# A change to a kernel

A Trainium2 kernel in Tile for eight cores. Each change is traced through the code before it is run; then its result is given, and at the end why.

## The reference

~~~python
import numpy as np
import jax
import jax.numpy as jnp
def _softmax(x, axis=-1):
    return jax.nn.softmax(x, axis=axis)
def _gelu(x):
    return jax.nn.gelu(x, approximate=True)
def _silu(x):
    return jax.nn.silu(x)
def _sigmoid(x):
    return jax.nn.sigmoid(x)
def _layernorm(x, axis=-1, eps=1e-05):
    m = jnp.mean(x, axis=axis, keepdims=True)
    v = jnp.var(x, axis=axis, keepdims=True)
    return (x - m) / jnp.sqrt(v + eps)
def _scatter_add(tgt, idx, src, axis=0):
    return tgt.at[idx].add(src)
def _segment_sum(src, seg, n):
    return jax.ops.segment_sum(src, seg, n)
kernel_name = 'mk_seq_postln_d1_jaxref_r4_0efc3c'
def setup_float32(seed: int=0):
    np.random.seed(seed)
    _w = jnp.asarray
    def _L0_attn_setup():
        import jax, jax.numpy as jnp
        import numpy as np
        key = jax.random.key(0)
        ks = jax.random.split(key, 6)
        B, T, D, N = (8, 1024, 256, 16)
        s = 0.02
        return {'x': jax.random.normal(ks[0], (B, T, D), jnp.float32), 'Wd': jax.random.normal(ks[1], (D, D), jnp.float32) * s, 'bd': jnp.zeros((D,), jnp.float32), 'Wb': jax.random.normal(ks[2], (D, N), jnp.float32) * s, 'bb': jnp.zeros((N,), jnp.float32), 'Wc': jax.random.normal(ks[3], (D, N), jnp.float32) * s, 'bc': jnp.zeros((N,), jnp.float32), 'Wo': jax.random.normal(ks[4], (D, D), jnp.float32) * s, 'bo': jnp.zeros((D,), jnp.float32), 'A': jax.random.normal(ks[5], (D, N), jnp.float32) * 0.01}
    _L0_attn_in = _L0_attn_setup()
    def _L0_ffn_setup():
        import jax, jax.numpy as jnp
        import numpy as np
        B, S, H, I, E = (2, 1024, 256, 128, 8)
        key = jax.random.key(0)
        ks = jax.random.split(key, 5)
        scale_h = 1.0 / np.sqrt(H)
        scale_i = 1.0 / np.sqrt(I)
        return {'hidden_states': jax.random.normal(ks[0], (B, S, H), dtype=jnp.float32), 'gate_w': jax.random.normal(ks[1], (E, H), dtype=jnp.float32) * scale_h, 'w_gate': jax.random.normal(ks[2], (E, I, H), dtype=jnp.float32) * scale_h, 'w_up': jax.random.normal(ks[3], (E, I, H), dtype=jnp.float32) * scale_h, 'w_down': jax.random.normal(ks[4], (E, H, I), dtype=jnp.float32) * scale_i}
    _L0_ffn_in = _L0_ffn_setup()
    _d = {'L0_attn_x': _L0_attn_in['x'], 'L0_attn_Wd': _L0_attn_in['Wd'], 'L0_attn_bd': _L0_attn_in['bd'], 'L0_attn_Wb': _L0_attn_in['Wb'], 'L0_attn_bb': _L0_attn_in['bb'], 'L0_attn_Wc': _L0_attn_in['Wc'], 'L0_attn_bc': _L0_attn_in['bc'], 'L0_attn_Wo': _L0_attn_in['Wo'], 'L0_attn_bo': _L0_attn_in['bo'], 'L0_attn_A': _L0_attn_in['A'], 'L0_ffn_gate_w': _L0_ffn_in['gate_w'], 'L0_ffn_w_gate': _L0_ffn_in['w_gate'], 'L0_ffn_w_up': _L0_ffn_in['w_up'], 'L0_ffn_w_down': _L0_ffn_in['w_down']}
    _x0 = _d['L0_attn_x']
    _d['L0_attn_x'] = jax.random.normal(jax.random.fold_in(jax.random.key(0), 1), (4, 1024, 256), dtype=_x0.dtype)
    del _x0
    return _d
def reference_float32(L0_attn_x, L0_attn_Wd, L0_attn_bd, L0_attn_Wb, L0_attn_bb, L0_attn_Wc, L0_attn_bc, L0_attn_Wo, L0_attn_bo, L0_attn_A, L0_ffn_gate_w, L0_ffn_w_gate, L0_ffn_w_up, L0_ffn_w_down):
    def _L0_attn_ref(x, Wd, bd, Wb, bb, Wc, bc, Wo, bo, A):
        import jax, jax.numpy as jnp
        import numpy as np
        delta = jax.nn.softplus(x @ Wd + bd)
        dbar = jnp.mean(delta, axis=-1, keepdims=True)
        Bt = x @ Wb + bb
        Ct = x @ Wc + bc
        sA = jax.nn.sigmoid(jnp.mean(A, axis=0))
        a = 1.0 - dbar
        b = dbar * Bt * sA
        def step(h, ab):
            at, bt = ab
            h = h * at + bt
            return (h, h)
        h0 = jnp.zeros((x.shape[0], A.shape[1]), x.dtype)
        _, hs = jax.lax.scan(step, h0, (jnp.swapaxes(a, 0, 1), jnp.swapaxes(b, 0, 1)))
        hs = jnp.swapaxes(hs, 0, 1)
        y = jnp.sum(hs * Ct, axis=-1, keepdims=True) * x
        return y @ Wo + bo
    def _L0_ffn_ref(hidden_states, gate_w, w_gate, w_up, w_down):
        import jax, jax.numpy as jnp
        import numpy as np
        B, S, H, I, E = (2, 1024, 256, 128, 8)
        b, s, h = hidden_states.shape
        x = hidden_states.reshape(-1, h)
        logits = x @ gate_w.T
        top_v = jnp.max(logits, axis=-1)
        sel = jnp.argmax(logits, axis=-1)
        rw = jax.nn.sigmoid(top_v)
        out = jnp.zeros_like(x)
        n_exp = gate_w.shape[0]
        for e in range(n_exp):
            mask = (sel == e).astype(x.dtype)
            xs = x * (rw * mask)[:, None]
            g = xs @ w_gate[e].T
            u = xs @ w_up[e].T
            out = out + u * jax.nn.silu(g) @ w_down[e].T
        return out.reshape(b, s, h)
    x = L0_attn_x
    x = _layernorm(x + _L0_attn_ref(x, L0_attn_Wd, L0_attn_bd, L0_attn_Wb, L0_attn_bb, L0_attn_Wc, L0_attn_bc, L0_attn_Wo, L0_attn_bo, L0_attn_A), axis=-1)
    x = _layernorm(x + _L0_ffn_ref(x, L0_ffn_gate_w, L0_ffn_w_gate, L0_ffn_w_up, L0_ffn_w_down), axis=-1)
    return x
_drawn_inputs = setup_float32
def setup_float32(seed=0):
    import zlib
    import numpy as np
    out = dict(_drawn_inputs(seed))
    spreads = {'L0_attn_bd': (0.0, 0.1),
     'L0_attn_bb': (0.0, 0.1),
     'L0_attn_bc': (0.0, 0.1),
     'L0_attn_bo': (0.0, 0.1)}
    factors = {}
    for name, (base, spread) in spreads.items():
        noise = np.random.default_rng([zlib.crc32(name.encode()), seed]).standard_normal(out[name].shape)
        drawn = base * np.exp(spread * noise) if base else spread * noise
        out[name] = jnp.asarray(drawn.astype(out[name].dtype))
    for name, factor in factors.items():
        out[name] = (out[name] * factor).astype(out[name].dtype)
    return out
def setup_inputs():
    return {k: jnp.asarray(v).astype(jnp.bfloat16) for k, v in setup_float32(0).items()}
def reference(**inputs):
    out = reference_float32(**{k: v.astype(jnp.float32) for k, v in inputs.items()})
    return jax.tree.map(lambda v: v.astype(jnp.bfloat16), out)
~~~

## The kernel

This version passes the check below.

~~~python
import math
from concourse import bass, mybir
from concourse.masks import make_identity
from concourse.libnrt import logical_to_physical_core_id, get_dma_mask_from_physical, PhysicalAddress
BF = mybir.dt.bfloat16
F32 = mybir.dt.float32
U32 = mybir.dt.uint32
ACT = mybir.ActivationFunctionType
OP = mybir.AluOpType
AX = mybir.AxisListType
ET = mybir.EngineType
T = 512
D = 256
N = 16
E = 8
I = 128
EPS = 1e-5
BIG = 1e30
def input_shard_spec():
    return {"L0_attn_x": (("core_a", "core_b"), None, None)}
def kernel(tc, ins, outs):
    nc = tc.nc
    out = outs[0]
    x = ins["L0_attn_x"]
    Wd, bd = ins["L0_attn_Wd"], ins["L0_attn_bd"]
    Wb, bb = ins["L0_attn_Wb"], ins["L0_attn_bb"]
    Wc, bc = ins["L0_attn_Wc"], ins["L0_attn_bc"]
    Wo, bo, A = ins["L0_attn_Wo"], ins["L0_attn_bo"], ins["L0_attn_A"]
    gw = ins["L0_ffn_gate_w"]
    w_gate, w_up, w_down = ins["L0_ffn_w_gate"], ins["L0_ffn_w_up"], ins["L0_ffn_w_down"]
    def mm(o, l, r, start=True, stop=True):
        nc.tensor.matmul(o, l, r, start=start, stop=stop)
    V, S, G = nc.vector, nc.scalar, nc.gpsimd
    row = lambda h: h[:].rearrange("(a d) -> a d", a=1)
    kp = lambda h: h[:, :].rearrange("(k p) d -> p k d", p=128)
    with tc.sbuf_pool(name="sb", bufs=1) as sb, tc.psum_pool(name="ps", bufs=1) as ps:
        def st(shape, dt, name):
            return sb.tile(shape, dt, name=name)
        bank = [ps.tile([128, 512], F32, name=f"bank{i}") for i in range(8)]
        xT = st([128, 2, 2 * T], BF, "xT")
        WoT = st([128, 2, D], BF, "WoT")
        x_tok = st([128, 4, D], BF, "x_tok")
        wgT = st([128, 2, E * I], BF, "wgT")
        wuT = st([128, 2, E * I], BF, "wuT")
        wdT = st([128, E * D], BF, "wdT")
        Wd_sb = st([128, 2, D], BF, "Wd_sb")
        Wo_sb = st([128, 2, D], BF, "Wo_sb")
        Wb_sb = st([128, 2, N], BF, "Wb_sb")
        A_sb = st([128, 2, N], BF, "A_sb")
        gw_sb = st([E, D], BF, "gw_sb")
        rbd = st([1, D], BF, "rbd")
        rbb = st([1, N], BF, "rbb")
        boB = st([128, D], BF, "boB")
        bcB = st([128, N], BF, "bcB")
        Wsm = st([128, 2, 32], BF, "Wsm")
        with tc.manual_schedule(engines={ET.PE, ET.DVE, ET.Activation, ET.Pool, ET.SP}):
            H = T // 2
            nc.sync.dma_start_transpose(out=xT[:, :, 0:T], in_=x[0][0:T])
            nc.scalar.dma_start(out=Wd_sb[:], in_=kp(Wd))
            nc.sync.dma_start_transpose(out=xT[:, :, T:2 * T], in_=x[0][T:2 * T])
            nc.scalar.dma_start(out=Wo_sb[:], in_=kp(Wo))
            nc.sync.dma_start_transpose(out=WoT[:], in_=Wo[:, :])
            pid = nc.sync.partition_id()
            nc.sync.dma_start(out=x_tok[:], in_=x[0][bass.ds((pid % 2) * T, T)].rearrange("(c p) d -> p c d", p=128))
            nc.sync.dma_start_transpose(out=wgT[:], in_=w_gate[:, :, :].rearrange("e i h -> (e i) h"))
            nc.sync.dma_start_transpose(out=wuT[:], in_=w_up[:, :, :].rearrange("e i h -> (e i) h"))
            nc.sync.dma_start_transpose(out=wdT[:].rearrange("p (o r) -> p o r", o=1), in_=w_down[:, :, :].rearrange("e h i -> (e h) i"))
            nc.gpsimd.dma_start(out=rbd[:], in_=row(bd))
            nc.gpsimd.dma_start(out=gw_sb[:], in_=gw[:, :])
            nc.gpsimd.dma_start(out=Wb_sb[:], in_=kp(Wb))
            nc.gpsimd.dma_start(out=rbb[:], in_=row(bb))
            identF = st([128, 128], F32, "identF")
            make_identity(nc, identF[:])
            nc.gpsimd.dma_start(out=A_sb[:], in_=kp(A))
            nc.gpsimd.dma_start(out=boB[:], in_=row(bo).to_broadcast([128, D]))
            nc.gpsimd.dma_start(out=Wsm[:, :, 0:N], in_=kp(Wc))
            nc.gpsimd.dma_start(out=bcB[:], in_=row(bc).to_broadcast([128, N]))
            warm = st([128, 256], F32, "warm")
            V.memset(warm[:], 0.0)
            tiny = st([128, 1], F32, "tiny")
            V.memset(tiny[:], 0.0)
            tiny2 = st([128, 2], F32, "tiny2")
            S.activation(tiny2[:, 0:1], tiny[:], ACT.Softplus)
            one = st([1, T], BF, "one")
            V.memset(one[:], 1.0)
            negD = st([128, N], BF, "negD")
            V.memset(negD[:], -1.0 / D)
            mhalf = st([128, 4], F32, "mhalf")
            V.memset(mhalf[:], -0.5)
            econ = st([N, 1], F32, "econ")
            V.memset(econ[:], math.e)
            warmb = warm[:].bitcast(BF)
            for i in range(6):
                mm(bank[7][:, :], warmb[:, 0:128], warmb[:, :])
            flagsrc = st([N, 2], F32, "flagsrc")
            V.memset(flagsrc[:, 0:1], 0.0)
            V.memset(flagsrc[:, 1:2], 1.0)
            iota8 = st([128, E], F32, "iota8")
            for e in range(E):
                V.memset(iota8[:, e:e + 1], float(e))
            vp = nc.vector.partition_id()
            flag = st([N, 1], F32, "flag")
            V.tensor_copy(flag[:], flagsrc[:, bass.ds(vp % 2, 1)])
            vown = (vp % 2) * T
            bB1, bB2 = bank[6], bank[7]
            pb, sm = bank[5], bank[1]
            bdT = st([128, 2], F32, "bdT")
            bbT = st([N, 1], F32, "bbT")
            for k in range(2):
                mm(bB1[:, k:k + 1], rbd[:, k * 128:(k + 1) * 128], one[:, 0:1])
            V.tensor_copy(bdT[:], bB1[:, 0:2])
            gsum = st([E, 1], F32, "gsum")
            gmean = st([E, 1], F32, "gmean")
            gwc = st([E, D], F32, "gwc")
            V.tensor_reduce(gsum[:], gw_sb[:], AX.X, OP.add)
            V.tensor_scalar(gmean[:], gsum[:], 1.0 / D, None, op0=OP.mult)
            ident = st([128, 128], BF, "ident")
            V.tensor_copy(ident[:], identF[:])
            V.tensor_scalar(gwc[:], gw_sb[:], gmean[:], None, op0=OP.subtract)
            sp0 = st([128, 2, T], BF, "sp0")
            sp1 = st([128, 2, T], BF, "sp1")
            def delta(banks, toks):
                for k in range(2):
                    for j in range(2):
                        mm(banks[k][:, :], Wd_sb[:, j, k * 128:(k + 1) * 128], xT[:, j, toks], j == 0, j == 1)
            def soft(bk, sp, k, sl):
                S.activation(sp[:, k, sl], bk[:, sl], ACT.Softplus, bias=bdT[:, k:k + 1], scale=1.0)
            def asum(dst, sp, off, n):
                mm(dst, one[:, 0:N], one[:, 0:n], True, False)
                for k in range(2):
                    mm(dst, negD[:, :], sp[:, k, off], False, k == 1)
            delta(bank[0:2], slice(0, T))
            for hh in range(2):
                for k in range(2):
                    soft(bank[k], sp0, k, slice(hh * H, hh * H + H))
            mm(bB2[0:N, 0:1], rbb[:, :], one[:, 0:1])
            V.tensor_scalar(bbT[:], bB2[0:N, 0:1], -1.0, None, op0=OP.mult)
            for j in range(2):
                mm(bB1[0:N, :], Wb_sb[:, j, :], xT[:, j, 0:T], j == 0, j == 1)
            nB = st([N, 2, T], F32, "nB")
            V.tensor_scalar(nB[:, 0, :], bB1[0:N, :], -1.0, bbT[:], op0=OP.mult, op1=OP.add)
            delta(bank[2:4], slice(T, 2 * T))
            for k in range(2):
                soft(bank[2 + k], sp1, k, slice(0, T))
            a0, a1, a2 = bank[4][0:N, 0:H], bank[0][0:N, 0:H], bank[4][0:N, :]
            asum(a0, sp0, slice(0, H), H)
            for k in range(2):
                nc.tensor.transpose(pb[:, 16 + k * 8:24 + k * 8], gwc[:, k * 128:(k + 1) * 128], identF[0:E, 0:E])
            for k in range(2):
                mm(pb[:, 48 + k:49 + k], boB[0:1, k * 128:(k + 1) * 128], one[:, 0:1])
            for k in range(2):
                mm(pb[0:N, 64:65], A_sb[:, k, :], negD[:, 0:1], k == 0, k == 1)
            for j in range(2):
                mm(bB2[0:N, :], Wb_sb[:, j, :], xT[:, j, T:2 * T], j == 0, j == 1)
            asum(a1, sp0, slice(H, T), H)
            S.activation(nB[:, 1, 0:128], bB2[0:N, 0:128], ACT.Identity, bias=bbT[:], scale=-1.0)
            S.activation(nB[:, 1, 128:T], bB2[0:N, 128:T], ACT.Identity, bias=bbT[:], scale=-1.0)
            S.activation(tiny2[:, 1:2], tiny[:], ACT.Silu)
            h1 = st([N, T], F32, "h1")
            h2 = st([N, T], F32, "h2")
            b1 = st([N, T], F32, "b1")
            b2 = st([N, T], F32, "b2")
            ownT = st([128, 2, T], BF, "ownT")
            If = st([N, 2, N], F32, "If")
            sA = st([N, 1], F32, "sA")
            nmA = st([N, 1], F32, "nmA")
            eA = st([N, 1], F32, "eA")
            eA1 = st([N, 1], F32, "eA1")
            Wlo = st([128, 2, 16], BF, "Wlo")
            boT = st([128, 2], BF, "boT")
            bog = st([128, E], F32, "bog")
            ghi = Wsm[:, :, 16:24]
            pg = pb[:, 16:32].rearrange("p (k e) -> p k e", k=2)
            pw = pb[:, 32:48].rearrange("p (k e) -> p k e", k=2)
            V.scalar_tensor_tensor(b1[:, 0:H], a0, -1.0, nB[:, 0, 0:H], op0=OP.add, op1=OP.mult)
            V.tensor_copy(ghi, pg)
            V.tensor_tensor_scan(h1[:, 0:H], a0, b1[:, 0:H], 0.0, OP.mult, OP.add)
            V.tensor_tensor(Wlo[:, :, 0:8], pg, ghi, op=OP.subtract)
            V.tensor_copy(boT[:], pb[:, 48:50])
            V.tensor_copy(nmA[:], pb[0:N, 64:65])
            V.scalar_tensor_tensor(b1[:, H:T], a1, -1.0, nB[:, 0, H:T], op0=OP.add, op1=OP.mult)
            V.tensor_copy(ownT[:], xT[:, :, bass.ds(vown, T)])
            V.tensor_tensor_scan(h1[:, H:T], a1, b1[:, H:T], h1[:, H - 1:H], OP.mult, OP.add)
            G.tensor_tensor(eA[:], econ[:], nmA[:], op=OP.pow)
            for d in range(2):
                n = 0
                for o in range(2):
                    for r in (Wsm[:, o, 16:24], Wlo[:, o, 0:8]):
                        mm(pb[:, 32 + d * 8:40 + d * 8], WoT[:, o, d * 128:(d + 1) * 128], r, n == 0, n == 3)
                        n += 1
            n = 0
            for k in range(2):
                for r in (Wsm[:, k, 16:24], Wlo[:, k, 0:8]):
                    mm(pb[:, 56:64], boT[:, k:k + 1].to_broadcast([128, 128]), r, n == 0, n == 3)
                    n += 1
            V.tensor_copy(Wsm[:, :, 24:32], pw)
            V.tensor_copy(bog[:], pb[:, 56:64])
            V.tensor_tensor(Wlo[:, :, 8:16], pw, Wsm[:, :, 24:32], op=OP.subtract)
            V.tensor_scalar(eA1[:], eA[:], 1.0, None, op0=OP.add)
            V.reciprocal(sA[:], eA1[:])
            asum(a2, sp1, slice(0, T), T)
            zv = lambda c: bank[2 + c // 2][:, (c % 2) * 256:(c % 2 + 1) * 256]
            def zmm(c):
                for j in range(2):
                    mm(zv(c), ownT[:, j, c * 128:(c + 1) * 128], Wo_sb[:, j, :], j == 0, j == 1)
            zmm(0)
            zmm(1)
            for c in range(4):
                for j in range(2):
                    l = ownT[:, j, c * 128:(c + 1) * 128]
                    mm(sm[:, c * 32:(c + 1) * 32], l, Wsm[:, j, :], j == 0, False)
                    mm(sm[:, c * 32 + 16:c * 32 + 32], l, Wlo[:, j, :], False, j == 1)
            zmm(2)
            zmm(3)
            def scan2(t0, t1, mid=()):
                tk = slice(t0, t1)
                V.scalar_tensor_tensor(b2[:, tk], a2[:, tk], -1.0, nB[:, 1, tk], op0=OP.add, op1=OP.mult)
                for f in mid:
                    f()
                init = h1[:, T - 1:T] if t0 == 0 else h2[:, t0 - 1:t0]
                V.tensor_tensor_scan(h2[:, tk], a2[:, tk], b2[:, tk], init, OP.mult, OP.add)
            def mk_if():
                V.tensor_scalar(If[:, 1, :], identF[0:N, 0:N], flag[:], sA[:], op0=OP.mult, op1=OP.mult)
            scan2(0, 128, [mk_if])
            V.scalar_tensor_tensor(If[:, 0, :], identF[0:N, 0:N], sA[:], If[:, 1, :], op0=OP.mult, op1=OP.subtract)
            sms = st([128, 4, 32], F32, "sms")
            V.tensor_copy(sms[:], sm[:, 0:128].rearrange("p (c f) -> p c f", c=4))
            Cb = st([128, 4, N], F32, "Cb")
            lx = st([128, 4, E], F32, "lx")
            def bcast(ap, n):
                return ap.unsqueeze(1).to_broadcast([128, 4, n])
            V.tensor_tensor(Cb[:], sms[:, :, 0:N], bcast(bcB[:], N), op=OP.add)
            xb = st([128, 4, D], F32, "xb")
            for c in range(4):
                G.tensor_tensor(xb[:, c, :], x_tok[:, c, :], boB[:], op=OP.add)
            hps = sm[:, 128:192]
            s = st([128, 4], F32, "s")
            v = st([128, 4, D], BF, "v")
            mv = st([128, 4, 2], F32, "mv")
            rh = st([128, 4], F32, "rh")
            rstd = st([128, 4], F32, "rstd")
            xsT = st([128, 4, 2, 128], BF, "xsT")
            mine = st([128, 4, D], BF, "mine")
            recv = st([128, 8, 4, D], BF, "recv")
            lg = st([128, 4, E], F32, "lg")
            mx = st([128, 4, 8], F32, "mx")
            ix = st([128, 4, 8], U32, "ix")
            ixf = st([128, 4], F32, "ixf")
            nb = st([128, 4, E], BF, "nb")
            th = st([128, 4], F32, "th")
            r = st([128, 4], F32, "r")
            xs = st([128, 4, D], BF, "xs")
            bn = st([128, 4, 6], F32, "bn")
            vr = st([128, 4], F32, "vr")
            jk = st([128, N], F32, "jk")
            zs = st([128, 4, D], F32, "zs")
            def ch_hps(c):
                mm(hps[:, c * N:(c + 1) * N], h1[:, c * 128:(c + 1) * 128], If[:, 0, :], True, False)
                mm(hps[:, c * N:(c + 1) * N], h2[:, c * 128:(c + 1) * 128], If[:, 1, :], False, True)
            def ch_s(c):
                V.tensor_tensor_reduce(jk[:], hps[:, c * N:(c + 1) * N], Cb[:, c, :], 1.0, 0.0, OP.mult, OP.add, s[:, c:c + 1])
            def ch_v_dve(c):
                V.scalar_tensor_tensor(v[:, c, :], zv(c), s[:, c:c + 1], xb[:, c, :], op0=OP.mult, op1=OP.add)
            def ch_v_act(c):
                S.activation(zs[:, c, :], zv(c), ACT.Identity, scale=s[:, c:c + 1])
                G.tensor_tensor(v[:, c, :], zs[:, c, :], xb[:, c, :], op=OP.add)
            def ch_bn(c):
                V.bn_stats(bn[:, c, :], v[:, c, :])
            def ch_ag(c):
                V.bn_aggr(mv[:, c, :], bn[:, c, :])
            def ch_vr(c):
                V.tensor_scalar(vr[:, c:c + 1], mv[:, c, 1:2], 4.0, 4.0 * EPS, op0=OP.mult, op1=OP.add)
            def ch_pow(c0, n):
                G.tensor_tensor(rh[:, c0:c0 + n], vr[:, c0:c0 + n], mhalf[:, 0:n], op=OP.pow)
            def ch_lg(c):
                V.scalar_tensor_tensor(lg[:, c, :], sms[:, c, 24:32], s[:, c:c + 1], lx[:, c, :], op0=OP.mult, op1=OP.add)
            def ch_mx(c):
                V.max(mx[:, c, :], lg[:, c, :])
            def ch_ix(c):
                V.max_index(ix[:, c, :], mx[:, c, :], lg[:, c, :])
            def ch_ixf(c):
                V.tensor_copy(ixf[:, c:c + 1], ix[:, c, 0:1])
            def ch_nb(c):
                V.tensor_scalar(nb[:, c, :], iota8[:], ixf[:, c:c + 1], -BIG, op0=OP.not_equal, op1=OP.mult)
            def ch_tanh(c):
                S.activation(th[:, c:c + 1], mx[:, c, 0:1], ACT.Tanh, scale=rh[:, c:c + 1])
            def ch_r(c):
                V.scalar_tensor_tensor(r[:, c:c + 1], th[:, c:c + 1], 1.0, rh[:, c:c + 1], op0=OP.add, op1=OP.mult)
            def ch_xs(c):
                V.tensor_scalar(xs[:, c, :], v[:, c, :], mv[:, c, 0:1], r[:, c:c + 1], op0=OP.subtract, op1=OP.mult)
            def ch_T(c):
                for k in range(2):
                    mm(sm[:, 256 + k * 128:384 + k * 128], xs[:, c, k * 128:(k + 1) * 128], ident[:])
                S.activation(xsT[:, c, :, :], sm[:, 256:512].rearrange("p (k t) -> p k t", k=2), ACT.Identity)
            gu_banks = [(bank[4], bank[6]), (bank[5], bank[7])]
            acc_bank = [bank[0], bank[2], bank[0], bank[2]]
            hs = {}
            def gu(k):
                c, g = k // 2, k % 2
                ub, gb = gu_banks[(k + 1) % 2]
                for e in range(4):
                    ee = 4 * g + e
                    oo = gb[:, e * 128:(e + 1) * 128]
                    for j in range(2):
                        mm(oo, wgT[:, j, ee * 128:(ee + 1) * 128], xsT[:, c, j, :], j == 0, False)
                    mm(oo, nb[:, c, ee:ee + 1].to_broadcast([128, 128]), ident[:], False, True)
                for e in range(4):
                    ee = 4 * g + e
                    for j in range(2):
                        mm(ub[:, e * 128:(e + 1) * 128], wuT[:, j, ee * 128:(ee + 1) * 128], xsT[:, c, j, :], j == 0, j == 1)
                sg = st([128, 512], BF, f"sg{k}")
                S.activation(sg[:], gb[:, :], ACT.Silu)
                hs[k] = (st([128, 512], BF, f"h{k}"), sg, ub)
            def hmul(k):
                h, sg, ub = hs[k]
                V.tensor_tensor(h[:], ub[:, :], sg[:], op=OP.mult)
            def down(k):
                c, g = k // 2, k % 2
                for e in range(4):
                    ee = 4 * g + e
                    mm(acc_bank[c][:, 0:256], hs[k][0][:, e * 128:(e + 1) * 128], wdT[:, ee * 256:(ee + 1) * 256], ee == 0, ee == 7)
            o = st([128, 4, D], F32, "o")
            bnf = st([128, 4, 6], F32, "bnf")
            m2 = st([128, 4, 2], F32, "m2")
            vrf = st([128, 4], F32, "vrf")
            r2 = st([128, 4], F32, "r2")
            nm2 = st([128, 4], F32, "nm2")
            def ln_a(c):
                V.scalar_tensor_tensor(o[:, c, :], v[:, c, :], rstd[:, c:c + 1], acc_bank[c][:, 0:256], op0=OP.mult, op1=OP.add)
                V.bn_stats(bnf[:, c, :], o[:, c, :])
                V.bn_aggr(m2[:, c, :], bnf[:, c, :])
                V.tensor_scalar(vrf[:, c:c + 1], m2[:, c, 1:2], EPS, None, op0=OP.add)
                G.tensor_tensor(r2[:, c:c + 1], vrf[:, c:c + 1], mhalf[:, 0:1], op=OP.pow)
            def ln_b(c, on_act):
                if on_act:
                    V.scalar_tensor_tensor(nm2[:, c:c + 1], m2[:, c, 0:1], -1.0, r2[:, c:c + 1], op0=OP.mult, op1=OP.mult)
                    S.activation(mine[:, c, :], o[:, c, :], ACT.Identity, bias=nm2[:, c:c + 1], scale=r2[:, c:c + 1])
                else:
                    V.tensor_scalar(mine[:, c, :], o[:, c, :], m2[:, c, 0:1], r2[:, c:c + 1], op0=OP.subtract, op1=OP.mult)
            def ms(r0, r1):
                G.memset(recv[:, r0:r1].rearrange("p a b c -> p (a b c)").bitcast(F32), 0.0)
            ch_hps(0); ch_s(0)
            V.tensor_tensor(lx[:], sms[:, :, 16:24], bcast(bog[:], E), op=OP.add)
            ch_v_dve(0); ch_lg(0); ch_bn(0); ch_mx(0); ch_ag(0); ch_ix(0); ch_vr(0); ch_pow(0, 1)
            scan2(128, 256, [lambda: ch_ixf(0)]); ch_nb(0); ch_hps(1); ch_tanh(0)
            ch_s(1)
            ch_r(0); ch_xs(0); ch_T(0)
            ch_v_dve(1); ch_lg(1); ch_bn(1); ch_mx(1); ch_ag(1); ch_ix(1); ch_vr(1); ch_pow(1, 1)
            ch_ixf(1); ch_tanh(1)
            gu(0)
            scan2(256, 512, [lambda: ch_nb(1)]); ch_hps(2); ch_hps(3)
            ch_r(1); ch_xs(1); hmul(0); ch_T(1)
            ch_s(2); ch_s(3); ch_v_act(2); ch_v_act(3)
            gu(1)
            ch_lg(2); ch_lg(3); ch_mx(2); ch_mx(3); ch_ix(2); ch_ix(3)
            V.tensor_copy(ixf[:, 2:4], ix[:, 2:4, 0])
            ch_nb(2); ch_nb(3)
            hmul(1); down(0)
            ch_bn(2); ch_bn(3); ch_ag(2); ch_ag(3)
            V.tensor_scalar(vr[:, 2:4], mv[:, 2:4, 1], 4.0, 4.0 * EPS, op0=OP.mult, op1=OP.add)
            ch_pow(2, 2); ch_tanh(2); ch_tanh(3)
            gu(2)
            V.tensor_scalar(rstd[:, 0:2], rh[:, 0:2], 2.0, None, op0=OP.mult)
            down(1)
            hmul(2)
            ch_r(2); ch_r(3); ch_xs(2); ch_xs(3); ch_T(2)
            V.tensor_scalar(rstd[:, 2:4], rh[:, 2:4], 2.0, None, op0=OP.mult)
            ms(1, 4); ms(4, 8)
        of = out[:, :, :].rearrange("a b c -> (a b) c").rearrange("(r c p) d -> p r c d", r=8, p=128)
        with tc.collective(replica_groups=[list(range(8))], shared_outs=[recv[:]], sems=4) as cc:
            def send(w, c0, c1):
                sem = cc.sems[w]
                for arm in tc.SwitchCoreId([ET.Pool], n=512):
                    rk = arm.logical % 8
                    base = arm.logical - rk
                    tp = logical_to_physical_core_id(base, arm.node_id_4)
                    tpa = PhysicalAddress.from_phys(tp, node_id=arm.node_id_4)
                    if rk != 0:
                        m = get_dma_mask_from_physical(arm.pa.phys, tp)
                        cc.remote_dma(recv[:, rk, c0:c1, :], mine[:, c0:c1, :], remote_sem=sem, pid=tpa.pnc, routing_id=tpa.rid, dma_engine_mask=m)
                    else:
                        cc.wait_entry_barrier(synchronizes=[recv[:, :, c0:c1, :]])
                        tot = sum(get_dma_mask_from_physical(logical_to_physical_core_id(base + k, arm.node_id_4), tp).bit_count() for k in range(1, 8))
                        cc.wait_inc(sem, tot, acquire=[recv[:, 1:8, c0:c1, :]])
                nc.sync.dma_start(out=of[:, 0, c0:c1, :], in_=mine[:, c0:c1, :])
                nc.sync.dma_start(out=of[:, 1:8, c0:c1, :], in_=recv[:, 1:8, c0:c1, :])
            with tc.manual_schedule(engines={ET.PE, ET.DVE, ET.Activation, ET.Pool, ET.SP}):
                gu(3); ch_T(3); down(2); ln_a(0); hmul(3)
                gu(4); down(3); ln_b(0, True); send(0, 0, 1); ln_a(1); hmul(4)
                gu(5); down(4); ln_b(1, True); send(1, 1, 2); hmul(5)
                gu(6); down(5); ln_a(2); hmul(6)
                gu(7); down(6); ln_b(2, True); send(2, 2, 3); hmul(7)
                down(7)
                ln_a(3); ln_b(3, False); send(3, 3, 4)
~~~

## The check

Each version is built for the chip and then run in the instruction-level simulator with its race detector on. The run must end, and the outputs must be finite and agree with the reference within bounds. A version can fail by a data race, a semaphore race, a deadlock, NaN or inf, wrong values, a read of memory that it has not written, or a refusal by the build. The simulator fills memory that was never written with NaN and refuses most reads of bytes that still belong to an earlier tile. Tile gives a tile its slot at its first write; tiles of one tag take their slots in the order in which the code first writes them, while other ready work may be reordered; a deadlock over slots is found when the kernel is built.

## Change 1, to the kernel above

~~~diff
--- before.py
+++ after.py
@@ -16,6 +16,7 @@
 I = 128
 EPS = 1e-5
 BIG = 1e30
+L = 48
 def input_shard_spec():
     return {"L0_attn_x": (("core_a", "core_b"), None, None)}
 def kernel(tc, ins, outs):
@@ -45,11 +46,10 @@
         wdT = st([128, E * D], BF, "wdT")
         Wd_sb = st([128, 2, D], BF, "Wd_sb")
         Wo_sb = st([128, 2, D], BF, "Wo_sb")
-        Wb_sb = st([128, 2, N], BF, "Wb_sb")
-        A_sb = st([128, 2, N], BF, "A_sb")
+        AW = st([128, 2, 2, L], BF, "AW")
         gw_sb = st([E, D], BF, "gw_sb")
         rbd = st([1, D], BF, "rbd")
-        rbb = st([1, N], BF, "rbb")
+        rbb = st([1, L], BF, "rbb")
         boB = st([128, D], BF, "boB")
         bcB = st([128, N], BF, "bcB")
         Wsm = st([128, 2, 32], BF, "Wsm")
@@ -67,11 +67,11 @@
             nc.sync.dma_start_transpose(out=wdT[:].rearrange("p (o r) -> p o r", o=1), in_=w_down[:, :, :].rearrange("e h i -> (e h) i"))
             nc.gpsimd.dma_start(out=rbd[:], in_=row(bd))
             nc.gpsimd.dma_start(out=gw_sb[:], in_=gw[:, :])
-            nc.gpsimd.dma_start(out=Wb_sb[:], in_=kp(Wb))
-            nc.gpsimd.dma_start(out=rbb[:], in_=row(bb))
+            nc.gpsimd.dma_start(out=AW[:, :, 1, 0:N], in_=kp(Wb))
+            nc.gpsimd.dma_start(out=rbb[:, 0:N], in_=row(bb))
             identF = st([128, 128], F32, "identF")
             make_identity(nc, identF[:])
-            nc.gpsimd.dma_start(out=A_sb[:], in_=kp(A))
+            nc.gpsimd.dma_start(out=AW[:, :, 0, 0:N], in_=kp(A))
             nc.gpsimd.dma_start(out=boB[:], in_=row(bo).to_broadcast([128, D]))
             nc.gpsimd.dma_start(out=Wsm[:, :, 0:N], in_=kp(Wc))
             nc.gpsimd.dma_start(out=bcB[:], in_=row(bc).to_broadcast([128, N]))
@@ -81,107 +81,117 @@
             V.memset(tiny[:], 0.0)
             tiny2 = st([128, 2], F32, "tiny2")
             S.activation(tiny2[:, 0:1], tiny[:], ACT.Softplus)
+            V.memset(AW[:], 0.0)
+            V.memset(rbb[:], 0.0)
             one = st([1, T], BF, "one")
             V.memset(one[:], 1.0)
-            negD = st([128, N], BF, "negD")
+            negD = st([128, L], BF, "negD")
             V.memset(negD[:], -1.0 / D)
+            V.memset(negD[:, N:32], 0.0)
             mhalf = st([128, 4], F32, "mhalf")
             V.memset(mhalf[:], -0.5)
-            econ = st([N, 1], F32, "econ")
+            econ = st([L, 1], F32, "econ")
             V.memset(econ[:], math.e)
             warmb = warm[:].bitcast(BF)
-            for i in range(6):
-                mm(bank[7][:, :], warmb[:, 0:128], warmb[:, :])
-            flagsrc = st([N, 2], F32, "flagsrc")
-            V.memset(flagsrc[:, 0:1], 0.0)
-            V.memset(flagsrc[:, 1:2], 1.0)
+            def dummy(n, b):
+                for _ in range(n):
+                    mm(bank[b][:, :], warmb[:, 0:128], warmb[:, :])
+            dummy(6, 7)
+            flagsrc = st([L, 2], F32, "flagsrc")
+            V.memset(flagsrc[:], 0.0)
+            V.memset(flagsrc[0:N, 0:1], 1.0)
+            V.memset(flagsrc[32:L, 1:2], 1.0)
             iota8 = st([128, E], F32, "iota8")
             for e in range(E):
                 V.memset(iota8[:, e:e + 1], float(e))
             vp = nc.vector.partition_id()
-            flag = st([N, 1], F32, "flag")
-            V.tensor_copy(flag[:], flagsrc[:, bass.ds(vp % 2, 1)])
+            fl = st([L, 1], F32, "fl")
+            V.tensor_copy(fl[:], flagsrc[:, bass.ds(vp % 2, 1)])
             vown = (vp % 2) * T
-            bB1, bB2 = bank[6], bank[7]
             pb, sm = bank[5], bank[1]
             bdT = st([128, 2], F32, "bdT")
-            bbT = st([N, 1], F32, "bbT")
             for k in range(2):
-                mm(bB1[:, k:k + 1], rbd[:, k * 128:(k + 1) * 128], one[:, 0:1])
-            V.tensor_copy(bdT[:], bB1[:, 0:2])
+                mm(bank[6][:, k:k + 1], rbd[:, k * 128:(k + 1) * 128], one[:, 0:1])
+            V.tensor_copy(bdT[:], bank[6][:, 0:2])
             gsum = st([E, 1], F32, "gsum")
             gmean = st([E, 1], F32, "gmean")
             gwc = st([E, D], F32, "gwc")
             V.tensor_reduce(gsum[:], gw_sb[:], AX.X, OP.add)
-            V.tensor_scalar(gmean[:], gsum[:], 1.0 / D, None, op0=OP.mult)
             ident = st([128, 128], BF, "ident")
             V.tensor_copy(ident[:], identF[:])
+            V.tensor_scalar(gmean[:], gsum[:], 1.0 / D, None, op0=OP.mult)
+            I48 = st([L, N], F32, "I48")
+            V.memset(I48[:], 0.0)
             V.tensor_scalar(gwc[:], gw_sb[:], gmean[:], None, op0=OP.subtract)
+            V.tensor_copy(rbb[:, 32:L], rbb[:, 0:N])
+            V.tensor_copy(AW[:, :, 1, 32:L], AW[:, :, 1, 0:N])
+            V.tensor_copy(I48[0:N, :], identF[0:N, 0:N])
+            V.tensor_copy(I48[32:L, :], identF[32:L, 32:L])
             sp0 = st([128, 2, T], BF, "sp0")
             sp1 = st([128, 2, T], BF, "sp1")
-            def delta(banks, toks):
-                for k in range(2):
-                    for j in range(2):
-                        mm(banks[k][:, :], Wd_sb[:, j, k * 128:(k + 1) * 128], xT[:, j, toks], j == 0, j == 1)
-            def soft(bk, sp, k, sl):
-                S.activation(sp[:, k, sl], bk[:, sl], ACT.Softplus, bias=bdT[:, k:k + 1], scale=1.0)
+            nB = st([L, 2, T], F32, "nB")
+            X = st([L, T], F32, "X")
+            b1 = st([L, T], F32, "b1")
+            b2 = st([L, T], F32, "b2")
+            def delta(dst, k, toks):
+                for j in range(2):
+                    mm(dst, Wd_sb[:, j, k * 128:(k + 1) * 128], xT[:, j, toks], j == 0, j == 1)
+            def soft(src, sp, k, sl):
+                S.activation(sp[:, k, sl], src, ACT.Softplus, bias=bdT[:, k:k + 1], scale=1.0)
             def asum(dst, sp, off, n):
-                mm(dst, one[:, 0:N], one[:, 0:n], True, False)
+                mm(dst, one[:, 0:L], one[:, 0:n], True, False)
                 for k in range(2):
                     mm(dst, negD[:, :], sp[:, k, off], False, k == 1)
-            delta(bank[0:2], slice(0, T))
+            def bsum(dst, toks, n):
+                for j in range(2):
+                    mm(dst, AW[:, j, 1, :], xT[:, j, toks], j == 0, False)
+                mm(dst, rbb[:, :], one[:, 0:n], False, True)
+            ha, hb = slice(0, H), slice(H, T)
             for hh in range(2):
                 for k in range(2):
-                    soft(bank[k], sp0, k, slice(hh * H, hh * H + H))
-            mm(bB2[0:N, 0:1], rbb[:, :], one[:, 0:1])
-            V.tensor_scalar(bbT[:], bB2[0:N, 0:1], -1.0, None, op0=OP.mult)
-            for j in range(2):
-                mm(bB1[0:N, :], Wb_sb[:, j, :], xT[:, j, 0:T], j == 0, j == 1)
-            nB = st([N, 2, T], F32, "nB")
-            V.tensor_scalar(nB[:, 0, :], bB1[0:N, :], -1.0, bbT[:], op0=OP.mult, op1=OP.add)
-            delta(bank[2:4], slice(T, 2 * T))
-            for k in range(2):
-                soft(bank[2 + k], sp1, k, slice(0, T))
-            a0, a1, a2 = bank[4][0:N, 0:H], bank[0][0:N, 0:H], bank[4][0:N, :]
-            asum(a0, sp0, slice(0, H), H)
+                    bk = bank[2 * hh + k][:, 0:H]
+                    delta(bk, k, slice(hh * H, hh * H + H))
+                    soft(bk, sp0, k, slice(hh * H, hh * H + H))
             for k in range(2):
                 nc.tensor.transpose(pb[:, 16 + k * 8:24 + k * 8], gwc[:, k * 128:(k + 1) * 128], identF[0:E, 0:E])
+            bsum(bank[6][0:L, ha], ha, H)
+            ownT = st([128, 2, T], BF, "ownT")
+            V.tensor_copy(ownT[:], xT[:, :, bass.ds(vown, T)])
+            a0, a1, a2 = bank[4][0:L, 0:H], bank[2][0:L, 0:H], bank[4][0:L, :]
+            asum(a0, sp0, ha, H)
+            delta(bank[0][:, :], 0, slice(T, 2 * T))
+            soft(bank[0][:, :], sp1, 0, slice(0, T))
+            bsum(bank[6][0:L, hb], hb, H)
             for k in range(2):
                 mm(pb[:, 48 + k:49 + k], boB[0:1, k * 128:(k + 1) * 128], one[:, 0:1])
+            delta(bank[1][:, :], 1, slice(T, 2 * T))
+            soft(bank[1][:, :], sp1, 1, slice(0, T))
+            asum(a1, sp0, hb, H)
+            bsum(bank[7][0:L, :], slice(T, 2 * T), T)
             for k in range(2):
-                mm(pb[0:N, 64:65], A_sb[:, k, :], negD[:, 0:1], k == 0, k == 1)
-            for j in range(2):
-                mm(bB2[0:N, :], Wb_sb[:, j, :], xT[:, j, T:2 * T], j == 0, j == 1)
-            asum(a1, sp0, slice(H, T), H)
-            S.activation(nB[:, 1, 0:128], bB2[0:N, 0:128], ACT.Identity, bias=bbT[:], scale=-1.0)
-            S.activation(nB[:, 1, 128:T], bB2[0:N, 128:T], ACT.Identity, bias=bbT[:], scale=-1.0)
+                mm(pb[0:L, 64:65], AW[:, k, 0, :], negD[:, 0:1], k == 0, k == 1)
+            S.activation(nB[32:L, 1, 0:128], bank[7][32:L, 0:128], ACT.Identity, scale=-1.0)
+            S.activation(nB[32:L, 1, 128:T], bank[7][32:L, 128:T], ACT.Identity, scale=-1.0)
             S.activation(tiny2[:, 1:2], tiny[:], ACT.Silu)
-            h1 = st([N, T], F32, "h1")
-            h2 = st([N, T], F32, "h2")
-            b1 = st([N, T], F32, "b1")
-            b2 = st([N, T], F32, "b2")
-            ownT = st([128, 2, T], BF, "ownT")
-            If = st([N, 2, N], F32, "If")
-            sA = st([N, 1], F32, "sA")
-            nmA = st([N, 1], F32, "nmA")
-            eA = st([N, 1], F32, "eA")
-            eA1 = st([N, 1], F32, "eA1")
+            Ifs = st([L, N], F32, "Ifs")
+            sA = st([L, 1], F32, "sA")
+            nmA = st([L, 1], F32, "nmA")
+            eA = st([L, 1], F32, "eA")
+            eA1 = st([L, 1], F32, "eA1")
             Wlo = st([128, 2, 16], BF, "Wlo")
             boT = st([128, 2], BF, "boT")
             bog = st([128, E], F32, "bog")
             ghi = Wsm[:, :, 16:24]
             pg = pb[:, 16:32].rearrange("p (k e) -> p k e", k=2)
             pw = pb[:, 32:48].rearrange("p (k e) -> p k e", k=2)
-            V.scalar_tensor_tensor(b1[:, 0:H], a0, -1.0, nB[:, 0, 0:H], op0=OP.add, op1=OP.mult)
             V.tensor_copy(ghi, pg)
-            V.tensor_tensor_scan(h1[:, 0:H], a0, b1[:, 0:H], 0.0, OP.mult, OP.add)
+            V.tensor_scalar(nB[:, 0, ha], bank[6][0:L, ha], -1.0, None, op0=OP.mult)
             V.tensor_tensor(Wlo[:, :, 0:8], pg, ghi, op=OP.subtract)
+            V.scalar_tensor_tensor(b1[:, ha], a0, -1.0, nB[:, 0, ha], op0=OP.add, op1=OP.mult)
+            V.tensor_copy(AW[:, :, 0, 32:L], AW[:, :, 0, 0:N])
+            V.tensor_tensor_scan(X[:, ha], a0, b1[:, ha], 0.0, OP.mult, OP.add)
             V.tensor_copy(boT[:], pb[:, 48:50])
-            V.tensor_copy(nmA[:], pb[0:N, 64:65])
-            V.scalar_tensor_tensor(b1[:, H:T], a1, -1.0, nB[:, 0, H:T], op0=OP.add, op1=OP.mult)
-            V.tensor_copy(ownT[:], xT[:, :, bass.ds(vown, T)])
-            V.tensor_tensor_scan(h1[:, H:T], a1, b1[:, H:T], h1[:, H - 1:H], OP.mult, OP.add)
-            G.tensor_tensor(eA[:], econ[:], nmA[:], op=OP.pow)
+            V.tensor_scalar(nB[:, 0, hb], bank[6][0:L, hb], -1.0, None, op0=OP.mult)
             for d in range(2):
                 n = 0
                 for o in range(2):
@@ -193,13 +203,15 @@
                 for r in (Wsm[:, k, 16:24], Wlo[:, k, 0:8]):
                     mm(pb[:, 56:64], boT[:, k:k + 1].to_broadcast([128, 128]), r, n == 0, n == 3)
                     n += 1
+            V.scalar_tensor_tensor(b1[:, hb], a1, -1.0, nB[:, 0, hb], op0=OP.add, op1=OP.mult)
+            V.tensor_copy(nmA[:], pb[0:L, 64:65])
             V.tensor_copy(Wsm[:, :, 24:32], pw)
+            V.tensor_tensor_scan(X[:, hb], a1, b1[:, hb], X[:, H - 1:H], OP.mult, OP.add)
+            V.tensor_tensor(Wlo[:, :, 8:16], pw, Wsm[:, :, 24:32], op=OP.subtract)
             V.tensor_copy(bog[:], pb[:, 56:64])
-            V.tensor_tensor(Wlo[:, :, 8:16], pw, Wsm[:, :, 24:32], op=OP.subtract)
-            V.tensor_scalar(eA1[:], eA[:], 1.0, None, op0=OP.add)
-            V.reciprocal(sA[:], eA1[:])
+            G.tensor_tensor(eA[:], econ[:], nmA[:], op=OP.pow)
             asum(a2, sp1, slice(0, T), T)
-            zv = lambda c: bank[2 + c // 2][:, (c % 2) * 256:(c % 2 + 1) * 256]
+            zv = lambda c: bank[3 - c // 2][:, (c % 2) * 256:(c % 2 + 1) * 256]
             def zmm(c):
                 for j in range(2):
                     mm(zv(c), ownT[:, j, c * 128:(c + 1) * 128], Wo_sb[:, j, :], j == 0, j == 1)
@@ -212,24 +224,26 @@
                     mm(sm[:, c * 32 + 16:c * 32 + 32], l, Wlo[:, j, :], False, j == 1)
             zmm(2)
             zmm(3)
-            def scan2(t0, t1, mid=()):
+            def b_own(t0, t1):
                 tk = slice(t0, t1)
-                V.scalar_tensor_tensor(b2[:, tk], a2[:, tk], -1.0, nB[:, 1, tk], op0=OP.add, op1=OP.mult)
-                for f in mid:
-                    f()
-                init = h1[:, T - 1:T] if t0 == 0 else h2[:, t0 - 1:t0]
-                V.tensor_tensor_scan(h2[:, tk], a2[:, tk], b2[:, tk], init, OP.mult, OP.add)
-            def mk_if():
-                V.tensor_scalar(If[:, 1, :], identF[0:N, 0:N], flag[:], sA[:], op0=OP.mult, op1=OP.mult)
-            scan2(0, 128, [mk_if])
-            V.scalar_tensor_tensor(If[:, 0, :], identF[0:N, 0:N], sA[:], If[:, 1, :], op0=OP.mult, op1=OP.subtract)
+                V.scalar_tensor_tensor(b2[32:L, tk], a2[32:L, tk], -1.0, nB[32:L, 1, tk], op0=OP.add, op1=OP.mult)
+            def s_own(t0, t1):
+                tk = slice(t0, t1)
+                init = X[32:L, T - 1:T] if t0 == 0 else X[32:L, t0 - 1:t0]
+                V.tensor_tensor_scan(X[32:L, tk], a2[32:L, tk], b2[32:L, tk], init, OP.mult, OP.add)
             sms = st([128, 4, 32], F32, "sms")
-            V.tensor_copy(sms[:], sm[:, 0:128].rearrange("p (c f) -> p c f", c=4))
             Cb = st([128, 4, N], F32, "Cb")
             lx = st([128, 4, E], F32, "lx")
             def bcast(ap, n):
                 return ap.unsqueeze(1).to_broadcast([128, 4, n])
+            b_own(0, 128)
+            V.tensor_scalar(eA1[:], eA[:], 1.0, None, op0=OP.add)
+            s_own(0, 128)
+            V.reciprocal(sA[:], eA1[:])
+            V.tensor_copy(sms[:], sm[:, 0:128].rearrange("p (c f) -> p c f", c=4))
+            V.tensor_scalar(Ifs[:], I48[:], fl[:], sA[:], op0=OP.mult, op1=OP.mult)
             V.tensor_tensor(Cb[:], sms[:, :, 0:N], bcast(bcB[:], N), op=OP.add)
+            V.tensor_tensor(lx[:], sms[:, :, 16:24], bcast(bog[:], E), op=OP.add)
             xb = st([128, 4, D], F32, "xb")
             for c in range(4):
                 G.tensor_tensor(xb[:, c, :], x_tok[:, c, :], boB[:], op=OP.add)
@@ -255,8 +269,7 @@
             jk = st([128, N], F32, "jk")
             zs = st([128, 4, D], F32, "zs")
             def ch_hps(c):
-                mm(hps[:, c * N:(c + 1) * N], h1[:, c * 128:(c + 1) * 128], If[:, 0, :], True, False)
-                mm(hps[:, c * N:(c + 1) * N], h2[:, c * 128:(c + 1) * 128], If[:, 1, :], False, True)
+                mm(hps[:, c * N:(c + 1) * N], X[:, c * 128:(c + 1) * 128], Ifs[:, :])
             def ch_s(c):
                 V.tensor_tensor_reduce(jk[:], hps[:, c * N:(c + 1) * N], Cb[:, c, :], 1.0, 0.0, OP.mult, OP.add, s[:, c:c + 1])
             def ch_v_dve(c):
@@ -293,7 +306,7 @@
                     mm(sm[:, 256 + k * 128:384 + k * 128], xs[:, c, k * 128:(k + 1) * 128], ident[:])
                 S.activation(xsT[:, c, :, :], sm[:, 256:512].rearrange("p (k t) -> p k t", k=2), ACT.Identity)
             gu_banks = [(bank[4], bank[6]), (bank[5], bank[7])]
-            acc_bank = [bank[0], bank[2], bank[0], bank[2]]
+            acc_bank = [bank[0], bank[3], bank[0], bank[3]]
             hs = {}
             def gu(k):
                 c, g = k // 2, k % 2
@@ -339,30 +352,31 @@
                     V.tensor_scalar(mine[:, c, :], o[:, c, :], m2[:, c, 0:1], r2[:, c:c + 1], op0=OP.subtract, op1=OP.mult)
             def ms(r0, r1):
                 G.memset(recv[:, r0:r1].rearrange("p a b c -> p (a b c)").bitcast(F32), 0.0)
-            ch_hps(0); ch_s(0)
-            V.tensor_tensor(lx[:], sms[:, :, 16:24], bcast(bog[:], E), op=OP.add)
+            ch_hps(0); dummy(6, 7); ch_s(0)
             ch_v_dve(0); ch_lg(0); ch_bn(0); ch_mx(0); ch_ag(0); ch_ix(0); ch_vr(0); ch_pow(0, 1)
-            scan2(128, 256, [lambda: ch_ixf(0)]); ch_nb(0); ch_hps(1); ch_tanh(0)
+            b_own(128, 256); ch_ixf(0); s_own(128, 256); ch_nb(0); ch_hps(1); dummy(4, 7); ch_tanh(0)
+            ch_r(0); ch_xs(0); ch_T(0)
+            gu(0)
             ch_s(1)
-            ch_r(0); ch_xs(0); ch_T(0)
             ch_v_dve(1); ch_lg(1); ch_bn(1); ch_mx(1); ch_ag(1); ch_ix(1); ch_vr(1); ch_pow(1, 1)
-            ch_ixf(1); ch_tanh(1)
-            gu(0)
-            scan2(256, 512, [lambda: ch_nb(1)]); ch_hps(2); ch_hps(3)
-            ch_r(1); ch_xs(1); hmul(0); ch_T(1)
+            ch_ixf(1); ch_tanh(1); ch_nb(1)
+            gu(1)
+            hmul(0); ch_r(1); ch_xs(1); ch_T(1); down(0)
+            gu(2)
+            b_own(256, 512); s_own(256, 512)
+            hmul(1); down(1)
+            ch_hps(2); ch_hps(3)
+            gu(3)
             ch_s(2); ch_s(3); ch_v_act(2); ch_v_act(3)
-            gu(1)
             ch_lg(2); ch_lg(3); ch_mx(2); ch_mx(3); ch_ix(2); ch_ix(3)
             V.tensor_copy(ixf[:, 2:4], ix[:, 2:4, 0])
+            hmul(2); down(2)
             ch_nb(2); ch_nb(3)
-            hmul(1); down(0)
             ch_bn(2); ch_bn(3); ch_ag(2); ch_ag(3)
             V.tensor_scalar(vr[:, 2:4], mv[:, 2:4, 1], 4.0, 4.0 * EPS, op0=OP.mult, op1=OP.add)
             ch_pow(2, 2); ch_tanh(2); ch_tanh(3)
-            gu(2)
             V.tensor_scalar(rstd[:, 0:2], rh[:, 0:2], 2.0, None, op0=OP.mult)
-            down(1)
-            hmul(2)
+            hmul(3)
             ch_r(2); ch_r(3); ch_xs(2); ch_xs(3); ch_T(2)
             V.tensor_scalar(rstd[:, 2:4], rh[:, 2:4], 2.0, None, op0=OP.mult)
             ms(1, 4); ms(4, 8)
@@ -385,10 +399,9 @@
                 nc.sync.dma_start(out=of[:, 0, c0:c1, :], in_=mine[:, c0:c1, :])
                 nc.sync.dma_start(out=of[:, 1:8, c0:c1, :], in_=recv[:, 1:8, c0:c1, :])
             with tc.manual_schedule(engines={ET.PE, ET.DVE, ET.Activation, ET.Pool, ET.SP}):
-                gu(3); ch_T(3); down(2); ln_a(0); hmul(3)
-                gu(4); down(3); ln_b(0, True); send(0, 0, 1); ln_a(1); hmul(4)
-                gu(5); down(4); ln_b(1, True); send(1, 1, 2); hmul(5)
-                gu(6); down(5); ln_a(2); hmul(6)
-                gu(7); down(6); ln_b(2, True); send(2, 2, 3); hmul(7)
+                gu(4); ln_a(0); ch_T(3); down(3); hmul(4)
+                gu(5); down(4); ln_b(0, True); send(0, 0, 1); ln_a(1); hmul(5)
+                gu(6); down(5); ln_b(1, True); send(1, 1, 2); hmul(6)
+                gu(7); down(6); ln_a(2); hmul(7); ln_b(2, True); send(2, 2, 3)
                 down(7)
                 ln_a(3); ln_b(3, False); send(3, 3, 4)
~~~

### Trace

1. The hunks, in order.
- `L = 48` is new.
- `Wb_sb` and `A_sb` become one tile `AW` [128, 2, 2, 48]; `rbb` widens to [1, 48].
- The Pool DMAs now write `AW[:, :, 1, 0:N]`, `rbb[:, 0:N]` and `AW[:, :, 0, 0:N]`.
- The constants: new memsets of `AW` and `rbb`; `negD` widens with a zero gap at 16:32; `flagsrc`, `fl` and `I48` get 48 rows; `dummy` writes a chosen bank.
- The softplus part: half 0 uses banks 0 and 1, half 1 uses banks 2 and 3, with `sp1` in banks 0 and 1 afterwards. `bsum` folds the bias into banks 6 and 7. `X` [48, 512] replaces `h1` and `h2`.
- `zv` becomes `bank[3 - c // 2]`. `scan2` splits into `b_own` and `s_own`.
- `ch_hps` becomes one matmul against `Ifs`. `acc_bank` uses bank 3 in place of bank 2.
- The schedule of `gu`, `hmul`, `down` and the last scan piece changes, and so does the tail.

2. Start partitions of the new operands. Writes and reads at `[32:L]` start at partition 32 with 16 rows: `nB[32:L, 1, 0:128]` from `bank[7][32:L, 0:128]`, `b2[32:L, tk]` from `a2[32:L, tk]`, and `I48[32:L, :]` from `identF[32:L, 32:L]`. Inputs and outputs share quadrant 1, so the rule on VectorE inputs in different quadrants is not touched. GpSimd's `pow` on `econ` and `nmA` reads SBUF only.

3. Are gap rows 16 to 31 finite? `negD[:, N:32]` is 0, so `asum` gives 1.0 there. `AW` and `rbb` are zero there, so `nB` is 0, `b1` is (1 − 1)·0 = 0 and `X` is 0. `I48` and `flagsrc` are zero there as well. No unwritten byte enters `mm(hps..., X..., Ifs[:, :])`; rows 0:32 come from the two full scans and rows 32:48 from full or own scans.

4. The core selection. For an even core `fl` is column 0, set to 1 in rows 0:16, so `Ifs` picks `X[0:16]`, the scan over tokens 0 to 511. For an odd core column 1 picks rows 32:48, which hold the second scan, seeded from `X[32:L, T - 1:T]`. That seed is read before the later pieces overwrite column 511. The selection matches the old `If`.

5. Who writes `AW` before its first read? In the printed order:
- `nc.gpsimd.dma_start(out=AW[:, :, 1, 0:N], in_=kp(Wb))`
- `nc.gpsimd.dma_start(out=rbb[:, 0:N], in_=row(bb))`
- `nc.gpsimd.dma_start(out=AW[:, :, 0, 0:N], in_=kp(A))`
- then, after `S.activation(tiny2[:, 0:1], ...)`, `V.memset(AW[:], 0.0)` and `V.memset(rbb[:], 0.0)`.

Does the memset come early because VectorE is idle? Dependencies are tracked over the traced accesses. The memsets overlap the DMA bytes and are traced after them, so each is a write-after-write that waits for its DMAs. The memset covers `[:]`, which includes columns 0:N. Both tiles are all zero afterwards, and no later DMA refills them.

6. Following the zeros. `V.tensor_copy(AW[:, :, 1, 32:L], AW[:, :, 1, 0:N])` and `V.tensor_copy(rbb[:, 32:L], rbb[:, 0:N])` copy zeros. `bsum` multiplies `AW[:, j, 1, :]` by `xT` and adds `rbb`: banks 6 and 7 receive 0. Then `nB` is 0, `b1` and `b2` are 0, and `X` is 0 in every row and column. `hps` is 0, `s` is 0, and `v` equals `xb`, which is `x + bo`. The attention term `y @ Wo` is missing for all tokens.

Size of the loss: Bt has spread about 0.02·16 = 0.32. With dbar near 0.8 and sA near 0.5, h is about 0.13. The sum over 16 of h·Ct is about 0.17, and through Wo the term is about 0.05 per element. That also shifts the router's logits, so tokens near a tie change expert, and those rows change by several tenths. All values stay finite.

7. The second half of `AW`. `mm(pb[0:L, 64:65], AW[:, k, 0, :], negD[:, 0:1], ...)` is traced before `V.tensor_copy(AW[:, :, 0, 32:L], AW[:, :, 0, 0:N])`. Rows 32:48 of `nmA` would be 0 even with a surviving A, giving sA = 0.5. The mean of A is under 0.001 in size, so this alone changes little. It is a fault of small effect.

8. The life of bank 4. `a2` is `bank[4][0:L, :]`, written by `asum(a2, ...)`. Its last reader is `b_own(256, 512); s_own(256, 512)`. Which bank does each `gu` take? `ub, gb = gu_banks[(k + 1) % 2]`:
- k = 0 gives banks 5 and 7.
- k = 1 gives banks 4 and 6.
- k = 2 gives banks 5 and 7 again.

The new order is `gu(0)`, chunk 1's chain, `gu(1)`, `hmul(0)`, `down(0)`, `gu(2)`, and only then `b_own(256, 512)`. `gu(1)` writes all 512 columns of bank 4 on 128 partitions with the up-projections. Both `a2[32:L, 256:512]` reads then see those values instead of 1 − dbar. The old order placed `scan2(256, 512, ...)` before `gu(1)`. Tile orders the accesses as traced, so this is no race; it is a wrong operand.

In this version the corruption is masked, since `nB` and the seed are zero: (u − 1)·0 is 0 and 0·u is 0. With nonzero B it would spoil chunks 2 and 3 on odd cores.

9. The remaining banks. `zv(0)` and `zv(1)` use bank 3, last read by `ch_v_dve(1)` before `down(2)` accumulates there. `zv(2)` and `zv(3)` use bank 2 after the reads of `a1`. `down(4)` returns to bank 0 after `ln_a(0)`, and `down(6)` to bank 3 after `ln_a(1)`. `dummy(6, 7)` and `dummy(4, 7)` overwrite bank 7 after both ScalarE reads into `nB[32:L, 1, ...]` and before `gu(0)` starts its groups there.

10. Accumulation bits. The single `ch_hps` matmul clears bank 1's bits, but the `sm` groups are closed by then, and the PSUM page of the Trainium skill says that only bits are cleared, not data. The four groups inside one `gu` bank run one after another.

11. A cycle between engines? Every wait follows the traced order. `ch_T(2)` precedes `gu(4)`, `ch_T(3)` precedes `gu(6)`, and `gu(3)` waits only on `hmul(1)`, traced before it. The send blocks and their semaphores are unchanged; `send(0)` to `send(3)` keep their order, each after its `ln_b`. No cycle is visible.

12. Weighing. The certain fault is step 5: the memsets erase Wb, bb and A after they are loaded, on every schedule, with finite results. Step 8 is a second independent fault of the same class, hidden here by the zeros. Nothing in the printed lines points to a build refusal, a race or NaN ahead of them. The only route to a pass would be bounds loose enough to hide a missing attention term and the flipped experts. The forecast is finite but wrong values.

Verdict before the run: it gives wrong values (chance of passing: 4 in 100).

### Result

The version gave wrong values.

~~~text
AssertionError: relative error 1.013005e-01 > 2e-2
assert 0.10130045812497354 < 0.02
~~~

## Trying a fix

Step 5 is the fault behind `relative error 1.013005e-01 > 2e-2`: the late memsets of `AW` and `rbb` must spare the loaded columns. Steps 7 and 8 then surface, so the `AW` copy must precede its matmul and `b_own(256, 512); s_own(256, 512)` must precede `gu(1)`.

~~~diff
--- before.py
+++ after.py
@@ -82,6 +82,6 @@
             tiny2 = st([128, 2], F32, "tiny2")
             S.activation(tiny2[:, 0:1], tiny[:], ACT.Softplus)
-            V.memset(AW[:], 0.0)
-            V.memset(rbb[:], 0.0)
+            V.memset(AW[:, :, :, N:32], 0.0)
+            V.memset(rbb[:, N:32], 0.0)
             one = st([1, T], BF, "one")
             V.memset(one[:], 1.0)
@@ -128,4 +128,5 @@
             V.tensor_copy(I48[0:N, :], identF[0:N, 0:N])
             V.tensor_copy(I48[32:L, :], identF[32:L, 32:L])
+            V.tensor_copy(AW[:, :, 0, 32:L], AW[:, :, 0, 0:N])
             sp0 = st([128, 2, T], BF, "sp0")
             sp1 = st([128, 2, T], BF, "sp1")
@@ -189,5 +190,4 @@
             V.tensor_tensor(Wlo[:, :, 0:8], pg, ghi, op=OP.subtract)
             V.scalar_tensor_tensor(b1[:, ha], a0, -1.0, nB[:, 0, ha], op0=OP.add, op1=OP.mult)
-            V.tensor_copy(AW[:, :, 0, 32:L], AW[:, :, 0, 0:N])
             V.tensor_tensor_scan(X[:, ha], a0, b1[:, ha], 0.0, OP.mult, OP.add)
             V.tensor_copy(boT[:], pb[:, 48:50])
@@ -361,8 +361,8 @@
             ch_v_dve(1); ch_lg(1); ch_bn(1); ch_mx(1); ch_ag(1); ch_ix(1); ch_vr(1); ch_pow(1, 1)
             ch_ixf(1); ch_tanh(1); ch_nb(1)
+            b_own(256, 512); s_own(256, 512)
             gu(1)
             hmul(0); ch_r(1); ch_xs(1); ch_T(1); down(0)
             gu(2)
-            b_own(256, 512); s_own(256, 512)
             hmul(1); down(1)
             ch_hps(2); ch_hps(3)
~~~

Columns 0:16 keep the loaded weights, 16:32 are zero and 32:48 are copied before every matmul that reads them, so no unwritten byte enters. With the last scan before `gu(1)`, `a2` is intact in bank 4. The moves follow the traced order and add no tile, so no cycle or space risk appears. What remains is a hidden fault in the unmasked 48-row path, such as rounding near a router tie, and that weighs little. Chance of passing: 90 in 100.

The patched version passed the check.

The run confirms that the three mends together give values within the bounds; no hunk was tested alone, and the patched version was not run on a chip. The patch cures the fault. It gives up the place of the last scan piece after `gu(2)`, so `gu(1)` must wait for that scan before writing bank 4. Clearing both whole tiles ahead of the Pool DMAs would mend the memsets as well.

## Why change 1 failed

Tile keeps the written order of overlapping writes, and a later write waits for the earlier one, except between two TensorE instructions, which get queue order only. Before the change no memset touched `Wb_sb`, `A_sb` or `rbb`, so the loads were their last writes. A run on a chip would lose the weights too, since the code itself orders the loss (not run).

Two rules govern what the zeros hid. A new matmul output may go over the columns of an earlier one in a bank only if the code writes the last read of those columns first: `scan2(256, 512, ...)` stood ahead of `gu(1)` before the change. A copied operand must be filled before the matmul that reads it: `A_sb` had no second half to fill.

The trace in hindsight. The forecast was right. Step 5 decided it, with step 6 carrying the zeros to `s`.

Step 6, "dbar near 0.8", is false: softplus at 0 is 0.693, and half the curvature 1/4 times a variance of 0.11 adds 0.014, giving about 0.71. Its h of 0.13 and term of 0.05 still hold roughly.

Step 11, "`gu(3)` waits only on `hmul(1)`", is false: it also reads `xsT` and `nb` of chunk 1, and bank 4 is read by the last scan piece. All are traced earlier.

Step 7's "under 0.001" is an estimate: a column mean has spread 0.01/16 = 0.000625, and the drawn values are not printed. Step 6's expert flips are also estimated.

The result settles that the bound is not loose enough.

To carry over. When a padded tile is cleared and also loaded by DMA, check that the clear is written before the load or spares the loaded columns: Tile keeps the written order of overlapping writes, so a later full memset silently erases the data. Keep tracing after the first such fault, since zeros can hide a second one.
